# A change to a kernel

A Trainium2 kernel in raw Bass. Each change is traced through the code before it is run; then its result is given, and at the end why.

## The inputs

From the reference program:

~~~python
kernel_name = 'mk_xattn_seq_d1_seqx_r2_9f31bb'
~~~

The reference program's inputs, by name, type and shape:

~~~text
x: float32 [16, 512, 512]
ctx_1024: float32 [16, 512, 512]
L0_xattn_wq: float32 [512, 512]
L0_xattn_wk: float32 [512, 512]
L0_xattn_wv: float32 [512, 512]
L0_xattn_bq: float32 [512]
L0_xattn_bk: float32 [512]
L0_xattn_bv: float32 [512]
L0_xattn_wo: float32 [512, 512]
L0_xattn_bo: float32 [512]
L0_xattn_ln1_g: float32 [512]
L0_xattn_ln1_b: float32 [512]
L0_xattn_ln2_g: float32 [512]
L0_xattn_ln2_b: float32 [512]
L0_xattn_w1: float32 [512, 2048]
L0_xattn_b1: float32 [2048]
L0_xattn_w2: float32 [2048, 512]
L0_xattn_b2: float32 [512]
~~~

## The kernel

This version passes the check below. Parts that the changes do not touch are left out, as marked.

~~~python
from contextlib import ExitStack
import concourse.bass as bass
from concourse import mybir
from concourse.alu_op_type import AluOpType as ALU
ACT = mybir.ActivationFunctionType
F32 = mybir.dt.float32
F32R = mybir.dt.float32r
BF16 = mybir.dt.bfloat16
P = 128
EPS = 1e-5
MASKED = 3.0e38
HEADS = 16
BANKS_S = 2
BANKS_D = 3
SLOTS_S = 4
LAG = 3
POS = [0, 1, 3, 2]
def tile_of(k):
    if k < 4:
        return 0, k, (0, 1)
    return 1, (k - 4) // 2, (2 + (k - 4) % 2,)
ACT_MOVES = (5, 9, 11)
def act_moves(k):
    return k in ACT_MOVES
def stage_a(nc, x, ctxT, wq, wk, wv, wo, vecs, bo, x1):
    B, S, D = x.shape
    HD = D // HEADS
    KT = D // P
    QT = S // P
    NG = HEADS // 4
    TG = 12
    TB = NG * TG
    SCALE = float(HD) ** -0.5
    HALF = D // 2
    COUNT = {"X": 4, "Q": 12, "K": 12, "V": 24, "R": 4, "O": 12, "B": 4}
    PRO = ["X0", "X1", "X2", "X3", "Q0", "K0", "V0a"]
    BESIDE = [
        [("B", {0: 4}), ("Q1", {0: 6, 1: 6}), ("K1", {2: 6, 3: 6}), ("R", {5: 4}), ("V1a", {6: 8, 7: 8, 8: 8}), ("O0", {10: 6, 11: 6})],
        [("Q2", {0: 6, 1: 6}), ("K2", {2: 6, 3: 6}), ("R", {4: 4}), ("O1", {5: 12}), ("O2", {7: 12}), ("O3", {8: 6, 9: 6}), ("V0b", {10: 12, 11: 12})],
        [("Q3", {0: 6, 1: 6}), ("K3", {2: 6, 3: 6}), ("R", {4: 4}), ("V1b", {5: 12, 6: 12}), ("X0", {7: 4}), ("X1", {8: 4}), ("X2", {9: 4}), ("X3", {10: 4})],
        [("Q0", {0: 6, 1: 6}), ("K0", {2: 6, 3: 6}), ("R", {4: 4}), ("V0a", {6: 8, 7: 4, 8: 4, 9: 4, 10: 4})],
    ]
    TAIL = [("R", {5: 4}), ("O0", {8: 12}), ("O1", {9: 12}), ("O2", {10: 12}), ("O3", {11: 12})]
    R_AT, PV1_AT, PV0_AT, O_PROD_AT, O_HIGH_AT, O_HIGH_LATE = 4, 5, 9, 6, 7, 10
    STATS_AT, NORMALISE_AT = (1, 3, 4, 4), (5, 6, 6, 7)
    def beside(groups, first, last):
        steps = [[] for _ in range(TG * len(groups))]
        for g, jobs in enumerate(groups):
            for job, at in jobs:
                if job == "R" and first and g == 0 or job == "B" and not first or job[0] == "O" and first:
                    continue
                if last and (job[0] == "X" or job in ("Q0", "K0", "V0a")):
                    continue
                done = 0
                for k, n in at.items():
                    steps[TG * g + k].append((job, done, done + n))
                    done += n
                assert done == COUNT[job[0]]
        return steps
    assert B > 2
    with ExitStack() as ctx:
        def sb(name, shape, dt=F32):
            return ctx.enter_context(nc.sbuf_tensor(name, shape, dt))
        def pb(name):
            return ctx.enter_context(nc.psum_tensor(name, [P, 512], F32))
        def sem(name):
            return ctx.enter_context(nc.semaphore(name))
        w_hi = [sb(f"{n}_hi", [P, KT, D], F32R) for n in ("wq", "wk", "wv", "wo")]
        w_lo = [sb(f"{n}_lo", [P, KT, D], F32R) for n in ("wq", "wk", "wv", "wo")]
        vec = sb("vec", [P, 5, 4])
        bqs = sb("bqs", [P, NG])
        bo_row = sb("bo_row", [P, D])
        xt = sb("xt", [P, QT, D])
        xnT_hi = sb("xnT_hi", [P, KT, S], F32R)
        xnT_lo = sb("xnT_lo", [P, KT, S], F32R)
        c_raw = sb("c_raw", [P, 2, S])
        cT_hi = sb("cT_hi", [P, KT, S], F32R)
        cT_lo = sb("cT_lo", [P, KT, S], F32R)
        st_hi = sb("st_hi", [P, 2, S], F32R)
        st_lo = sb("st_lo", [P, 2, S], F32R)
        stack = sb("stack", [P, 2, 2, 4, S], F32R)
        v_sb = sb("v_sb", [P, QT, D])
        sm = sb("sm", [P, SLOTS_S, 512])
        pT = sb("pT", [P, 4, 1280])
        rT = sb("rT", [P, 512])
        oT_hi = sb("oT_hi", [P, NG, S], F32R)
        oT_lo = sb("oT_lo", [P, NG, S], F32R)
        mask = sb("mask", [P, 512], BF16)
        ident = sb("ident", [P, P])
        mins = sb("mins", [P, 2, 16])
        sums = sb("sums", [P, 2, 16])
        recips = sb("recips", [P, 2, 16])
        stats = sb("stats", [P, QT, 6])
        mv = sb("mv", [P, QT, 2])
        ve = sb("ve", [P, QT])
        rstd = sb("rstd", [P, QT])
        nhalf = sb("nhalf", [P, QT])
        pT_flat = pT[:].rearrange("p a b -> p (a b)")
        raw = [pT_flat[:, 0:KT * D], pT_flat[:, KT * D:2 * KT * D], sm[:].rearrange("p t n -> p (t n)"),
               pT_flat[:, 0:KT * D]]
        assert SLOTS_S * 512 == KT * D
        wq_scaled = v_sb[:].rearrange("p t n -> p (t n)")
        bvx = rT[:].rearrange("p (t m) -> p t m", t=KT)
        bank_s = [pb(f"bank_s{i}") for i in range(BANKS_S)]
        bank_t = [pb(f"bank_t{i}") for i in range(2)]
        bank_v = pb("bank_v")
        bank_d = [pb(f"bank_d{i}") for i in range(BANKS_D)]
        vec_in, bo_in = sem("vec_in"), sem("bo_in")
        raw_in = [sem(f"raw_in{i}") for i in range(4)]
        x_in, res_in, stored = sem("x_in"), sem("res_in"), sem("stored")
        c_in = [sem(f"c_in{i}") for i in range(2)]
        stacked = sem("stacked")
        carriers = sem("carriers")
        ready = sem("ready")
        consts, bias_mm, scaled, w_hi_done, w_lo_done, wo_lo_done, bvx_ok, bias_ok = (
            sem(n) for n in ("consts", "bias_mm", "scaled", "w_hi_done", "w_lo_done", "wo_lo_done", "bvx_ok", "bias_ok"))
        scored, masked, probs, transposed, pv_done = (
            sem(n) for n in ("scored", "masked", "probs", "transposed", "pv_done"))
        moved = [sem(f"moved{i}") for i in range(2)]
        recip_ok, rexp_ok, o_prod, oT_hi_ok, oT_done = (
            sem(n) for n in ("recip_ok", "rexp_ok", "o_prod", "oT_hi_ok", "oT_done"))
        dense = sem("dense")
        d_free = [sem(f"d_free{i}") for i in range(BANKS_D)]
        qk_hi, x_hi = sem("qk_hi"), sem("x_hi")
        bn_ok, mv_ok, ve_ok, rstd_ok, xn_ok, c_hi_ok, c_done, res_ok = (
            sem(n) for n in ("bn_ok", "mv_ok", "ve_ok", "rstd_ok", "xn_ok", "c_hi_ok", "c_done", "res_ok"))
        def jobs_of(steps):
            order, ends = [], {}
            for n, slot in enumerate(steps):
                for job, first, _ in slot:
                    if first == 0:
                        order.append((job, n // TG))
                    ends[job, n // TG] = n
            return order, ends
        class Iteration:
            def __init__(self, b, start, steps, per_batch=0, first=False, last=False, tail=False):
                self.b, self.start, self.steps, self.per_batch = b, start, steps, per_batch
                self.first, self.last, self.tail = first, last, tail
                self.order, self.ends = jobs_of(steps)
            def place(self, job, g):
                if g < 0:
                    return {"V0a": -1}[job]
                return self.order.index((job, g))
            def bank(self, job, g):
                return (self.start + self.place(job, g)) % BANKS_D
            def done(self, job, g):
                return self.b * self.per_batch + (self.start + self.place(job, g) + 1)
            def bank_wait(self, job, g):
                return self.b * (self.per_batch // BANKS_D) + ((self.start + self.place(job, g)) // BANKS_D + 1)
            def bank_read(self, job, g):
                return self.b * (self.per_batch // BANKS_D) + ((self.start + self.place(job, g)) // BANKS_D + 2)
            def ended(self, n):
                return [job for job, at in self.ends.items() if at == n]
        def count(steps):
            return len(jobs_of(steps)[0])
        pro = Iteration(0, 0, [[(job, 0, COUNT[job[0]])] for job in PRO], first=True)
        first_plan, mid_plan, last_plan = (beside(BESIDE, *ends) for ends in ((True, False), (False, False), (False, True)))
        PER = count(mid_plan)
        assert PER % BANKS_D == 0
        mid_start = len(PRO) + count(first_plan)
        def over_batches(eng, body):
            body(Iteration(0, len(PRO), first_plan, first=True))
            with eng.Fori(1, B - 1) as b:
                body(Iteration(b, mid_start - PER, mid_plan, per_batch=PER))
            last_start = mid_start + (B - 2) * PER
            body(Iteration(B - 1, last_start, last_plan, last=True))
            body(Iteration(B, last_start + count(last_plan), beside([TAIL], False, False), tail=True))
        x_v = x.rearrange("b (t p) d -> b p t d", p=P)
        x1_v = x1.rearrange("b (t p) d -> b p t d", p=P)
        c_v = ctxT.rearrange("b (t p) s -> b p t s", p=P)
        block = ctx.enter_context(nc.Block())
        @block.sync
        def _(sp):
            def one(view, b):
                return view[bass.ds(b, 1)].rearrange("o p t d -> p (o t) d")
            def load_c(m, fb):
                sp.dma_start(c_raw[:, fb % 2, :], one(c_v, m)[:, fb, :]).then_inc(c_in[fb % 2], 16)
            def stack_parts(it, w, job, g, par, G):
                def copy(part, src):
                    sp.dma_start(stack[32 * part:32 * part + 32, par, w, :, :].bitcast(F32),
                                 src[:, w, :].bitcast(F32)).then_inc(stacked, 16)
                sp.wait_ge(qk_hi, G * 2 + (w + 1))
                for part in ((0, 1), (0, 2))[w]:
                    copy(part, st_hi)
                sp.wait_ge(d_free[it.bank(job, g)], it.bank_read(job, g))
                copy(2 - w, st_lo)
            sp.sem_inc(stored, 16)
            sp.dma_start(vec[:], vecs).then_inc(vec_in, 16)
            sp.dma_start(xt[:], one(x_v, 0)).then_inc(x_in, 16)
            def load_weight(i):
                sp.dma_start(raw[i].rearrange("p (t n) -> p t n", t=KT),
                             (wq, wk, wv, wo)[i].rearrange("(t p) n -> p t n", p=P)).then_inc(raw_in[i], 16)
            load_weight(0)
            load_c(0, 0)
            load_c(0, 1)
            load_weight(1)
            load_weight(2)
            sp.dma_start(bo_row[:], bo.partition_broadcast(P)).then_inc(bo_in, 16)
            sp.wait_ge(c_done, 1)
            load_c(0, 2)
            sp.wait_ge(c_done, 2)
            load_c(0, 3)
            sp.wait_ge(scaled, KT)
            sp.wait_ge(bias_mm, 1)
            load_weight(3)
            for w, job in enumerate(("Q0", "K0")):
                stack_parts(pro, w, job, 0, 0, 0)
            def stacks(it, g):
                if g > 0:
                    sp.wait_ge(scored, it.b * TB + TG * g)
                    sp.sem_inc(carriers, 1)
                elif not it.first:
                    sp.wait_ge(scored, it.b * TB)
                    sp.sem_inc(carriers, 1)
                for w, name in enumerate("QK"):
                    stack_parts(it, w, f"{name}{(g + 1) % NG}", g, (g + 1) % 2, it.b * NG + (g + 1))
            def store(it, t):
                g = 0 if it.tail or t == 0 else 1
                sp.wait_ge(d_free[it.bank(f"O{t}", g)], it.bank_read(f"O{t}", g))
                sp.dma_start(one(x1_v, it.b - 1)[:, t, :], xt[:, t, :]).then_inc(stored, 16)
            def body(it):
                b = it.b
                if it.tail:
                    for t in range(QT):
                        store(it, t)
                    return
                if not it.last:
                    sp.wait_ge(c_done, b * 4 + 4)
                    load_c(b + 1, 0)
                    load_c(b + 1, 1)
                for g in range(2):
                    stacks(it, g)
                    if not it.first:
                        for t in ((0,), (1, 2, 3))[g]:
                            store(it, t)
                if it.first:
                    sp.wait_ge(dense, pro.done("X3", 0))
                else:
                    sp.wait_ge(stored, b * 64 + 16)
                if not it.last:
                    sp.dma_start(xt[:], one(x_v, b + 1)).then_inc(x_in, 16)
                stacks(it, 2)
                if not it.last:
                    sp.wait_ge(c_done, b * 4 + 5)
                    load_c(b + 1, 2)
                    sp.wait_ge(c_done, b * 4 + 6)
                    load_c(b + 1, 3)
                    sp.wait_ge(dense, it.done("X3", 2))
                sp.dma_start(xt[:], one(x_v, b)).then_inc(res_in, 16)
                if not it.last:
                    stacks(it, 3)
            over_batches(sp, body)
            sp.wait_ge(stored, 64 * B + 16)
        @block.tensor
        def _(pe):
            def split_product(out, lh, ll, rh, rl, first, last):
                pe.matmul(out, lh, rh, start=first, stop=False)
                pe.matmul(out, lh, rl, start=False, stop=False)
                return pe.matmul(out, ll, rh, start=False, stop=last)
            def dense_step(it, job, g, i, j):
                kind, bank = job[0], bank_d[it.bank(job, g)]
                if i == 0:
                    pe.wait_ge(d_free[it.bank(job, g)], it.bank_wait(job, g))
                if kind == "X":
                    t, m = int(job[1]), (0 if it is pro else it.b + 1)
                    pe.wait_ge(xn_ok, m * QT + (t + 1))
                    for f in range(KT):
                        mm = pe.transpose(bank[:, P * f:P * f + P], xt[:, t, P * f:P * f + P], ident[:])
                elif kind == "B":
                    pe.wait_ge(bvx_ok, 1)
                    pe.wait_ge(raw_in[3], 16)
                    for kt in range(KT):
                        mm = pe.matmul(bank[:], bvx[:, kt, :], raw[3][:, D * kt:D * kt + D],
                                       start=(kt == 0), stop=(kt == KT - 1))
                elif kind == "R":
                    pe.wait_ge(rexp_ok, it.b * NG + g)
                    for c in range(QT):
                        mm = pe.transpose(bank[:, P * c:P * c + P],
                                          rT[:, P * c:P * c + P], ident[:])
                else:
                    t = int(job[1])
                    if i == 0 and job == "O0" and not it.tail:
                        pe.wait_ge(wo_lo_done, 1)
                    if i == 0 and job == "O0":
                        pe.wait_ge(oT_done, it.b * NG + 1)
                    if i == 0 and job == "Q0":
                        for m in range(QT - BANKS_D, QT):
                            x, xg = f"X{m}", 0 if it is pro else 2
                            pe.wait_ge(d_free[it.bank(x, xg)], it.bank_read(x, xg))
                    for n in range(i, j):
                        tile, at = divmod(n, 12)
                        kt, part = divmod(at, 3)
                        if job == "K0" and part == 0:
                            pe.wait_ge(c_done, (0 if it is pro else it.b * 4 + 4) + (kt + 1))
                        cols, out = slice(P * t, P * t + P), bank[:]
                        if kind == "Q":
                            left, right, rows = w_of[0], xnT, slice(0, S)
                        elif kind == "K":
                            left, right, rows = w_of[1], cT, slice(0, S)
                        elif kind == "V":
                            left, right = cT, w_of[2]
                            cols = slice(P * (2 * t + tile), P * (2 * t + tile) + P)
                            rows = slice(HALF * "ab".index(job[2]), HALF * "ab".index(job[2]) + HALF)
                            out = bank[:, HALF * tile:HALF * tile + HALF]
                        else:
                            left, right, rows = oT, w_of[3], slice(0, D)
                            cols = slice(P * POS[t], P * POS[t] + P)
                        mm = pe.matmul(out, left[part // 2][:, kt, cols], right[part % 2][:, kt, rows],
                                       start=(at == 0), stop=(at == 11))
                if j == COUNT[kind]:
                    mm.then_inc(dense, 1)
            def score(it, n):
                g, k = divmod(n, TG)
                _, r, qts = tile_of(k)
                if k == 0:
                    pe.wait_ge(stacked, it.b * (96 * NG) + 96 * (g + 1))
                pe.wait_ge(masked, it.b * TB + (n + 1))
                off = 0
                for qt in qts:
                    w = P * (qt + 1)
                    mm = pe.matmul(bank_s[n % BANKS_S][:, off:off + w], stack[0:96, g % 2, 0, r, P * qt:P * qt + P],
                                   stack[0:96, g % 2, 1, r, 0:w], start=True, stop=True)
                    off += w
                mm.then_inc(scored, 1)
            def p_transpose(it, n):
                k = n % TG
                _, r, qts = tile_of(k)
                pe.wait_ge(probs, it.b * TB + (n + 1))
                pe.wait_ge(moved[n % 2], it.b * (TB // 2) + (n // 2 + 1))
                for c in range(sum(qt + 1 for qt in qts)):
                    mm = pe.transpose(bank_t[n % 2][:, P * c:P * c + P], sm[:, n % SLOTS_S, P * c:P * c + P], ident[:])
                mm.then_inc(transposed, 1)
            def pv(it, g, pair):
                last_tile = TG * g + (3 if pair == 0 else 11)
                for i in range(2):
                    pe.wait_ge(moved[i], it.b * (TB // 2) + ((last_tile + 1) // 2 + 1))
                if pair == 0:
                    pe.wait_ge(o_prod, it.b * NG + (g + 1))
                if g in (0, 2):
                    name = f"V{pair}{'ab'[g // 2]}"
                    at = {"V0a": -1, "V1a": 0, "V0b": 1, "V1b": 2}[name]
                    pe.wait_ge(d_free[it.bank(name, at)], it.bank_read(name, at))
                if pair == 0:
                    parts = [(0, 0, 256, 0), (1, 256, 128, 128)]
                else:
                    parts = [(0, 384, 256, 256), (1, 640, 256, 256), (2, 896, 256, 256), (3, 1152, 128, 256)]
                for j, at, w, to in parts:
                    for r in range(4):
                        h = 4 * (g % NG) + r
                        mm = pe.matmul(bank_v[32 * r:32 * r + 32, to:to + w], v_sb[:, j, HD * h:HD * h + HD],
                                       pT[:, r, at:at + w], start=(j == 0), stop=(j == len(parts) - 1),
                                       skip_group_check=True)
                mm.then_inc(pv_done, 1)
            w_of = list(zip(w_hi, w_lo))
            xnT, cT, oT = (xnT_hi, xnT_lo), (cT_hi, cT_lo), (oT_hi, oT_lo)
            pe.sem_inc(transposed, SLOTS_S)
            pe.sem_inc(pv_done, 2)
            pe.wait_ge(consts, 1)
            for job in PRO:
                if job == "Q0":
                    pe.wait_ge(vec_in, 16)
                    pe.wait_ge(raw_in[0], 16)
                    for g in range(NG):
                        for kt in range(KT):
                            mm = pe.matmul(bank_s[0][:, g:g + 1], raw[0][:, D * kt + P * g:D * kt + P * g + P],
                                           vec[:, 1, kt:kt + 1], start=(kt == 0), stop=(kt == KT - 1))
                    mm.then_inc(bias_mm, 1)
                    pe.wait_ge(w_lo_done, 1)
                if job == "K0":
                    pe.wait_ge(w_lo_done, 2)
                if job == "V0a":
                    pe.wait_ge(w_lo_done, 3)
                dense_step(pro, job, 0, 0, COUNT[job[0]])
            def body(it):
                for n, steps in enumerate(it.steps):
                    g, k = divmod(n, TG)
                    if not it.tail:
                        score(it, n)
                    for job, i, j in steps:
                        dense_step(it, job, g, i, j)
                    if k == PV1_AT and not (it.first and g == 0):
                        pv(it, g - 1, 1)
                    if k == PV0_AT and not it.tail:
                        pv(it, g, 0)
                    if n >= LAG and not it.tail or n < LAG and not it.first:
                        p_transpose(it, n - LAG)
            over_batches(pe, body)
        def move_tile(eng, copy, it, n):
            g, k = divmod(n, TG)
            pair, r, qts = tile_of(k)
            eng.wait_ge(transposed, it.b * TB + (n + 1 + SLOTS_S))
            eng.wait_ge(pv_done, it.b * (2 * NG) + (2 * g + pair + 1))
            bank = bank_t[n % 2]
            if pair == 0:
                out, src = pT[:, r, 0:384], bank[:, 0:384]
            else:
                qt = qts[0]
                first = 0 if qt == 3 else P
                out = pT[:, r, 384:1280].rearrange("p (c q) -> p c q", q=P)[:, first // P::2, :]
                src = bank[:, 0:P * (qt + 1)].rearrange("p (c q) -> p c q", q=P)
            copy(out, src).then_inc(moved[n % 2], 1)
        @block.vector
        def _(dve):
            V = nc.vector
            def layer_norm_stats(m, t):
                if t == 0:
                    dve.wait_ge(x_in, m * 16 + 16)
                V.bn_stats(stats[:, t, :], xt[:, t, :]).then_inc(bn_ok, 1)
                if t < QT - 1:
                    return
                for t in range(QT):
                    dve.wait_ge(bn_ok, m * QT + (t + 1))
                    dve.sem_inc(carriers, 1)
                    V.bn_aggr(mv[:, t, :], stats[:, t, :]).then_inc(mv_ok, 1)
                dve.wait_ge(mv_ok, m * QT + QT)
                V.tensor_scalar(ve[:], mv[:, :, 1], EPS, None, ALU.add).then_inc(ve_ok, 1)
            def normalise(m, t):
                if t == 0:
                    dve.wait_ge(rstd_ok, m + 1)
                V.tensor_scalar(xt[:, t, :], xt[:, t, :], mv[:, t, 0:1], rstd[:, t:t + 1],
                                ALU.subtract, ALU.mult).then_inc(xn_ok, 1)
            def x_low(it, job, g, m):
                t = int(job[1])
                dve.wait_ge(x_hi, m * QT + (t + 1))
                cols = slice(P * t, P * t + P)
                V.tensor_tensor(xnT_lo[:, :, cols], bank_d[it.bank(job, g)][:].rearrange("p (f c) -> p f c", f=KT),
                                xnT_hi[:, :, cols].bitcast(F32), ALU.subtract).then_inc(d_free[it.bank(job, g)], 1)
            def qk_low(it, job, g, G):
                w, hg, bank = "QK".index(job[0]), int(job[1]), it.bank(job, g)
                dve.wait_ge(qk_hi, G * 2 + (w + 1))
                bias = bqs[:, hg:hg + 1] if w == 0 else vec[:, 3, hg:hg + 1]
                V.scalar_tensor_tensor(st_lo[:, w, :], bank_d[bank][:], bias, st_hi[:, w, :].bitcast(F32),
                                       ALU.add, ALU.subtract).then_inc(d_free[bank], 1)
            def mask_and_max(it, n):
                g, k = divmod(n, TG)
                _, r, qts = tile_of(k)
                dve.wait_ge(scored, it.b * TB + (n + 1))
                dve.wait_ge(transposed, it.b * TB + (n + 1))
                dve.sem_inc(carriers, 1)
                off = 0
                for qt in qts:
                    w = P * (qt + 1)
                    c = 4 * POS[qt] + r
                    op = V.tensor_tensor_reduce(sm[:, n % SLOTS_S, off:off + w], bank_s[n % BANKS_S][:, off:off + w],
                                                mask[:, 512 - w:512], 1.0, 0.0, ALU.add, ALU.min,
                                                mins[:, g % 2, c:c + 1])
                    off += w
                op.then_inc(masked, 1)
            def o_product(it, g):
                dve.wait_ge(d_free[it.bank("R", g + 1)], it.bank_read("R", g + 1))
                dve.wait_ge(pv_done, it.b * (2 * NG) + (2 * g + 4))
                V.tensor_tensor(rT[:], bank_v[:], rT[:], ALU.mult).then_inc(o_prod, 1)
            dve.sem_inc(masked, BANKS_S)
            dve.sem_inc(o_prod, 1)
            for i in range(2):
                dve.sem_inc(moved[i], 1)
            for i in range(BANKS_D):
                dve.sem_inc(d_free[i], 1)
            dve.wait_ge(vec_in, 16)
            V.tensor_copy(bvx, vec[:, 4, :].unsqueeze(2).to_broadcast([P, KT, P])).then_inc(bvx_ok, 1)
            for t in range(QT):
                layer_norm_stats(0, t)
            dve.wait_ge(raw_in[0], 16)
            for kt in range(KT):
                V.tensor_scalar(wq_scaled[:, D * kt:D * kt + D], raw[0][:, D * kt:D * kt + D],
                                vec[:, 0, kt:kt + 1], -SCALE, ALU.mult, ALU.mult).then_inc(scaled, 1)
            for t in range(QT):
                normalise(0, t)
            def weight_low(i, done):
                dve.wait_ge(w_hi_done, i + 1)
                V.tensor_tensor(w_lo[i][:].rearrange("p t n -> p (t n)"), raw[i] if i else wq_scaled,
                                w_hi[i][:].rearrange("p t n -> p (t n)").bitcast(F32),
                                ALU.subtract).then_inc(done, 1)
            weight_low(0, w_lo_done)
            for t in range(QT):
                x_low(pro, f"X{t}", 0, 0)
            dve.wait_ge(bias_mm, 1)
            V.tensor_tensor(bqs[:], bank_s[0][:, 0:NG], vec[:, 2, :], ALU.add).then_inc(bias_ok, 1)
            dve.wait_ge(bias_ok, 1)
            V.tensor_scalar(bqs[:], bqs[:], -SCALE, None, ALU.mult).then_inc(scaled, 1)
            weight_low(1, w_lo_done)
            dve.wait_ge(scaled, KT + 1)
            qk_low(pro, "Q0", 0, 0)
            weight_low(2, w_lo_done)
            qk_low(pro, "K0", 0, 0)
            weight_low(3, wo_lo_done)
            dve.wait_ge(consts, 2)
            def body(it):
                for n in range(len(it.steps) + it.tail):
                    g, k = divmod(n, TG)
                    if not it.tail:
                        mask_and_max(it, n)
                    if (n > LAG and not it.tail or n <= LAG and not it.first) and not act_moves((n - LAG - 1) % TG):
                        move_tile(dve, V.tensor_copy, it, n - LAG - 1)
                    beside_previous = g < NG and not (it.first and g == 0) and n < len(it.steps)
                    if k == 1 and beside_previous:
                        dve.wait_ge(probs, it.b * TB + TG * g)
                        V.reciprocal(recips[:, (g - 1) % 2, :], sums[:, (g - 1) % 2, :]).then_inc(recip_ok, 1)
                    if k == O_PROD_AT and beside_previous:
                        o_product(it, g - 1)
                    if not it.last and not it.tail and g == 2:
                        for t in range(QT):
                            if k == STATS_AT[t]:
                                layer_norm_stats(it.b + 1, t)
                        for t in range(QT):
                            if k == NORMALISE_AT[t]:
                                normalise(it.b + 1, t)
                    for job, jg in it.ended(n - 1):
                        if job[0] == "X":
                            x_low(it, job, jg, it.b + 1)
                        if job[0] in "QK":
                            qk_low(it, job, jg, it.b * NG + (jg + 1))
                    for job, jg in it.ended(n):
                        if job == "B":
                            dve.wait_ge(dense, it.done(job, jg))
                            dve.wait_ge(bo_in, 16)
                            V.tensor_tensor(bo_row[:], bank_d[it.bank(job, jg)][:], bo_row[:],
                                            ALU.add).then_inc(d_free[it.bank(job, jg)], 1)
                        if job[0] == "O":
                            t, bank = int(job[1]), it.bank(job, jg)
                            dve.wait_ge(dense, it.done(job, jg))
                            dve.wait_ge(res_ok, it.b * QT + (t + 1 - QT))
                            V.tensor_tensor(xt[:, t, :], bank_d[bank][:], xt[:, t, :],
                                            ALU.add).then_inc(d_free[bank], 1)
            over_batches(dve, body)
        @block.scalar
        def _(act):
            A = nc.scalar
            def x_high(it, job, g):
                t = int(job[1])
                act.wait_ge(dense, it.done(job, g))
                A.copy(xnT_hi[:, :, P * t:P * t + P],
                       bank_d[it.bank(job, g)][:].rearrange("p (f c) -> p f c", f=KT)).then_inc(x_hi, 1)
            def qk_high(it, job, g, G):
                w, hg, bank = "QK".index(job[0]), int(job[1]), it.bank(job, g)
                act.wait_ge(dense, it.done(job, g))
                if it is not pro:
                    act.wait_ge(stacked, G * 96)
                bias = bqs[:, hg:hg + 1] if w == 0 else vec[:, 3, hg:hg + 1]
                A.activation(st_hi[:, w, :], bank_d[bank][:], ACT.Identity, bias=bias,
                             scale=1.0).then_inc(qk_hi, 1)
            def v_copy(it, job, g):
                t, half, bank = int(job[1]), "ab".index(job[2]), it.bank(job, g)
                act.wait_ge(dense, it.done(job, g))
                ahead = 1 if g == NG - 1 else 0
                if not (it.first and not ahead):
                    act.wait_ge(pv_done, it.b * (2 * NG) + (2 * NG * (ahead - 1) + 4 * half + 6))
                A.copy(v_sb[:, 2 * t:2 * t + 2, HALF * half:HALF * half + HALF],
                       bank_d[bank][:].rearrange("p (t c) -> p t c", t=2)).then_inc(d_free[bank], 1)
# ... lines 550 to 562 left out
            def r_copy(it, g):
                bank = it.bank("R", g + 1)
                act.wait_ge(dense, it.done("R", g + 1))
                A.copy(rT[:], bank_d[bank][:]).then_inc(d_free[bank], 1)
            def o_high(it, g):
                act.wait_ge(o_prod, it.b * NG + (g + 2))
                if g == 0 and not it.first:
                    act.wait_ge(dense, it.done("O3", 1))
                A.copy(oT_hi[:, g % NG, :], rT[:]).then_inc(oT_hi_ok, 1)
            def weight_high(i):
                act.wait_ge(raw_in[i], 16)
                A.copy(w_hi[i][:].rearrange("p t n -> p (t n)"), raw[i] if i else wq_scaled).then_inc(w_hi_done, 1)
# ... lines 575 to 579 left out
            act.wait_ge(scaled, KT + 1)
            qk_high(pro, "Q0", 0, 0)
            weight_high(2)
            qk_high(pro, "K0", 0, 0)
            weight_high(3)
            v_copy(pro, "V0a", 0)
            def body(it):
                for n in range(len(it.steps)):
# ... lines 588 to 606 left out
        def _(pool):
            G_ = nc.gpsimd
            def context(m, fb):
                pool.wait_ge(c_in[fb % 2], m * 32 + 16 * (fb // 2 + 1))
                pool.sem_inc(carriers, 1)
                G_.tensor_copy(cT_hi[:, fb, :], c_raw[:, fb % 2, :]).then_inc(c_hi_ok, 1)
                pool.wait_ge(c_hi_ok, m * 4 + (fb + 1))
                G_.tensor_tensor(out=cT_lo[:, fb, :], in0=c_raw[:, fb % 2, :], in1=cT_hi[:, fb, :].bitcast(F32),
                                 op=ALU.subtract).then_inc(c_done, 1)
            def inverse_root(m):
                pool.wait_ge(ve_ok, m + 1)
                G_.tensor_tensor(out=rstd[:], in0=ve[:], in1=nhalf[:], op=ALU.pow).then_inc(rstd_ok, 1)
            def expand(it, g):
                pool.wait_ge(recip_ok, it.b * NG + (g + 1))
                pool.wait_ge(oT_done, it.b * NG + (g + 1))
                pool.sem_inc(carriers, 1)
                G_.tensor_copy(rT[:].rearrange("p (c r d) -> p c r d", c=4, r=4), recips[:, g % 2, :].rearrange("p (c r) -> p c r", c=4).unsqueeze(3)
                               .to_broadcast([P, 4, 4, HD])).then_inc(rexp_ok, 1)
            def o_low(it, g):
                pool.wait_ge(oT_hi_ok, it.b * NG + (g + 1))
                G_.tensor_tensor(out=oT_lo[:, g % NG, :], in0=rT[:], in1=oT_hi[:, g % NG, :].bitcast(F32),
                                 op=ALU.subtract).then_inc(oT_done, 1)
# ... lines 629 to 642 left out
            def body(it):
# ... lines 644 to 654 left out
                if not it.last:
                    pool.wait_ge(dense, it.done("V1b", 2))
                    for fb in range(KT):
                        context(it.b + 1, fb)
# ... lines 659 to 667 left out
def stage_b(nc, x1, w1, w2, vecs, b2, out):
    B, S, D = x1.shape
    F = w1.shape[1]
    KT = D // P
    FT = F // P
    QT = S // P
    WC = F // 512
    FC = FT // WC
    RING_H = 4
    with ExitStack() as ctx:
        def sb(name, shape, dt=F32):
            return ctx.enter_context(nc.sbuf_tensor(name, shape, dt))
        def pb(name):
            return ctx.enter_context(nc.psum_tensor(name, [P, 512], F32))
        def sem(name):
            return ctx.enter_context(nc.semaphore(name))
# ... lines 684 to 722 left out
        def over_chunks(eng, body):
            body(0, True, False)
            with eng.Fori(1, B - 1) as c:
                body(c, False, False)
            body(B - 1, False, True)
# ... lines 728 to 730 left out
            def one(view, b):
                return view[bass.ds(b, 1)].rearrange("o p t d -> p (o t) d")
# ... lines 733 to 745 left out
            def body(c, first, last):
                sp.wait_ge(stored, c * 64 + 16)
                sp.dma_start(xr[:], one(x_v, c)).then_inc(xr_in, 16)
                if not last:
                    sp.wait_ge(x_t, c * QT + QT)
                    sp.dma_start(xn[:], one(x_v, c + 1)).then_inc(xn_in, 16)
                for t in range(QT):
                    sp.wait_ge(summed, c * QT + (t + 5))
                    sp.dma_start(one(out_v, c)[:, t, :], xr[:, t, :]).then_inc(stored, 16)
# ... lines 755 to 757 left out
        def _(pe):
            def split_product(o, lh, ll, rh, rl, first, last):
                pe.matmul(o, lh, rh, start=first, stop=False)
                pe.matmul(o, lh, rl, start=False, stop=False)
                return pe.matmul(o, ll, rh, start=False, stop=last)
            def x_transpose(m, t):
                pe.wait_ge(xn_ok, m * QT + (t + 1))
                pe.wait_ge(hT_ok, m * QT + (t + 1))
                for f in range(KT):
                    mm = pe.transpose(bank_x[t % 2][:, P * f:P * f + P], xn[:, t, P * f:P * f + P], ident[:])
                mm.then_inc(x_t, 1)
            def hidden(c, f):
                if f == 0:
                    pe.wait_ge(hT_ok, c * QT + (QT + 2))
                pe.wait_ge(gelu, c * FT + (f + 1))
                cols = slice(P * f, P * f + P)
                for kt in range(KT):
                    mm = split_product(bank_f[f % 2][:], w1_hi[:, kt, cols], w1_lo[:, kt, cols],
                                       hT_hi[:, kt, :], hT_lo[:, kt, :], kt == 0, kt == KT - 1)
                mm.then_inc(ffn1, 1)
            def output(c, f):
                pe.wait_ge(g_ok, c * FT + (f + 3))
                for t in range(QT):
                    if f == 0:
                        pe.wait_ge(summed, c * QT + (t + 1))
                    cols = slice(P * t, P * t + P)
                    mm = split_product(bank_o[t][:], g_hi[:, f % RING_H, cols], g_lo[:, f % RING_H, cols],
                                       w2_hi[:, f, :], w2_lo[:, f, :], f == 0, f == FT - 1)
                mm.then_inc(ffn2, 1)
            def bias_product(wc, bank):
                pe.wait_ge(raw_in[0], 16 * (wc + 1))
                for f in range(FC):
                    for kt in range(KT):
                        mm = pe.matmul(bank[:, f:f + 1], raw[:, 0, kt, P * f:P * f + P],
                                       vec[:, KT + kt:KT + kt + 1], start=(kt == 0), stop=(kt == KT - 1))
                mm.then_inc(b1_mm, 1)
# ... lines 794 to 799 left out
            def body(c, first, last):
                for f in range(FT):
                    wc, at = divmod(f, FC)
                    if first and at == 0:
                        pe.wait_ge(w1_ok, wc + 1)
                    if f == 0 and first:
                        pe.wait_ge(b1_ok, 1)
                    hidden(c, f)
                    if first and at == 0 and wc < WC - 1:
                        bias_product(wc + 1, bank_b[wc + 1])
                    if f >= 2:
# ... lines 811 to 822 left out
        def _(dve):
            V = nc.vector
            def layer_norm_stats(m):
                dve.wait_ge(xn_in, m * 16 + 16)
                for t in range(QT):
                    V.bn_stats(stats[:, t, :], xn[:, t, :]).then_inc(bn_ok, 1)
                for t in range(QT):
                    dve.wait_ge(bn_ok, m * QT + (t + 1))
                    dve.sem_inc(carriers, 1)
                    V.bn_aggr(mv[:, t, :], stats[:, t, :]).then_inc(mv_ok, 1)
                dve.wait_ge(mv_ok, m * QT + QT)
                V.tensor_scalar(ve[:], mv[:, :, 1], EPS, None, ALU.add).then_inc(ve_ok, 1)
            def normalise(m, t):
                if t == 0:
                    dve.wait_ge(rstd_ok, m + 1)
                V.tensor_scalar(xn[:, t, :], xn[:, t, :], mv[:, t, 0:1], rstd[:, t:t + 1],
                                ALU.subtract, ALU.mult).then_inc(xn_ok, 1)
            def x_low(m, t):
                dve.wait_ge(hT_hi_ok, m * QT + (t + 1))
                cols = slice(P * t, P * t + P)
                V.tensor_tensor(hT_lo[:, :, cols], bank_x[t % 2][:].rearrange("p (f c) -> p f c", f=KT),
                                hT_hi[:, :, cols].bitcast(F32), ALU.subtract).then_inc(hT_ok, 1)
            def split_gelu(c, f):
                dve.wait_ge(gelu, c * FT + (f + 3))
                dve.wait_ge(ffn2, c * FT + (f + 1))
                V.tensor_copy(g_hi[:, f % RING_H, :], g_sb[:, f % 2, :]).then_inc(g_hi_ok, 1)
                dve.wait_ge(g_hi_ok, c * FT + (f + 1))
                V.tensor_tensor(g_lo[:, f % RING_H, :], g_sb[:, f % 2, :], g_hi[:, f % RING_H, :].bitcast(F32),
                                ALU.subtract).then_inc(g_ok, 1)
# ... lines 852 to 856 left out
            def scale_w1(wc):
                dve.wait_ge(b1_mm, wc + 1)
                V.tensor_tensor(b1s[:, FC * wc:FC * wc + FC], bank_b[wc][:, 0:FC],
                                vec[:, 2 * KT + FC * wc:2 * KT + FC * wc + FC], ALU.add).then_inc(b1_ok, 1)
                for kt in range(KT):
                    V.tensor_scalar(raw[:, 0, kt, :], raw[:, 0, kt, :], vec[:, kt:kt + 1], None,
                                    ALU.mult).then_inc(scaled, 1)
            def w1_low(wc):
                dve.wait_ge(w1_hi_ok, wc + 1)
                fs = slice(512 * wc, 512 * wc + 512)
                V.tensor_tensor(w1_lo[:, :, fs], raw[:, 0, :, :], w1_hi[:, :, fs].bitcast(F32),
                                ALU.subtract).then_inc(w1_ok, 1)
# ... lines 869 to 874 left out
            def body(c, first, last):
                for f in range(FT):
                    split_gelu(c, f)
                    wc, at = divmod(f, FC)
                    if first and wc < WC - 1:
                        if at == 0:
                            scale_w1(wc + 1)
                        if at == 1:
                            w1_low(wc + 1)
                    if not last:
# ... lines 885 to 898 left out
        def _(act):
            A = nc.scalar
            def x_high(m, t):
                act.wait_ge(x_t, m * QT + (t + 1))
                A.copy(hT_hi[:, :, P * t:P * t + P],
                       bank_x[t % 2][:].rearrange("p (f c) -> p f c", f=KT)).then_inc(hT_hi_ok, 1)
            def w1_high(wc):
                act.wait_ge(scaled, KT * (wc + 1))
                A.copy(w1_hi[:, :, 512 * wc:512 * wc + 512], raw[:, 0, :, :]).then_inc(w1_hi_ok, 1)
            def w2_high(wc):
                act.wait_ge(raw_in[1], 16 * (wc + 1))
                A.copy(w2_hi[:, FC * wc:FC * wc + FC, :], raw[:, 1, :, :]).then_inc(w2_hi_ok, 1)
# ... lines 911 to 915 left out
            def body(c, first, last):
                for f in range(FT):
# ... lines 918 to 921 left out
                    A.activation(g_sb[:, f % 2, :], bank_f[f % 2][:], ACT.Gelu, bias=b1s[:, f:f + 1],
                                 scale=1.0).then_inc(gelu, 1)
                    wc, at = divmod(f, FC)
                    if first and wc < WC - 1:
                        if at == 1:
                            w1_high(wc + 1)
                        if at == 2:
                            w2_high(wc + 1)
                if not last:
# ... lines 931 to 934 left out
        def _(pool):
            G_ = nc.gpsimd
            def inverse_root(m):
                pool.wait_ge(ve_ok, m + 1)
                G_.tensor_tensor(out=rstd[:], in0=ve[:], in1=nhalf[:], op=ALU.pow).then_inc(rstd_ok, 1)
# ... lines 940 to 946 left out
            def w2_low(wc):
                pool.wait_ge(w2_hi_ok, wc + 1)
                fs = slice(FC * wc, FC * wc + FC)
                G_.tensor_tensor(out=w2_lo[:, fs, :], in0=raw[:, 1, :, :], in1=w2_hi[:, fs, :].bitcast(F32),
                                 op=ALU.subtract).then_inc(w2_ok, 1)
            def body(c, first, last):
                if first:
                    for wc in range(WC):
                        w2_low(wc)
                    inverse_root(1)
                pool.wait_ge(xr_in, c * 16 + 16)
                for t in range(QT):
                    G_.tensor_tensor(out=xr[:, t, :], in0=xr[:, t, :], in1=b2_row[:], op=ALU.add).then_inc(xr_ok, 1)
                if not last and not first:
                    inverse_root(c + 1)
            over_chunks(pool, body)
def build(nc, x, ctxT, wq, wk, wv, wo, vecs_a, bo, w1, w2, vecs_b, b2, out):
    x1 = nc.dram_tensor("x1_scratch", tuple(x.shape), F32).ap()
    stage_a(nc, x, ctxT, wq, wk, wv, wo, vecs_a, bo, x1)
    stage_b(nc, x1, w1, w2, vecs_b, b2, out)
def kernel(x, ctx_1024, **w):
# ... lines 968 to 971 left out
    D = x.shape[-1]
    def by_columns(v):
        return np.asarray(v).reshape(-1, P).T
    def feature_major(v):
        return v.reshape(*v.shape[:-1], HEADS // 4, 4, D // HEADS).swapaxes(-1, -2).reshape(v.shape)
# ... lines 977 to 993 left out
    args = [nc.dram_tensor(k, v.shape, mybir.dt.from_np(v.dtype), kind="ExternalInput").ap()
            for k, v in arrays.items()]
    out = nc.dram_tensor("out", x.shape, F32, kind="ExternalOutput").ap()
# ... lines 997 to 1000 left out
~~~

## The check

Each version is built for the chip and then run in the instruction-level simulator with its race detector on. The run must end, and the outputs must be finite and agree with the reference within bounds. A version can fail by a data race, a semaphore race, a deadlock, NaN or inf, wrong values, a read of memory that it has not written, or a refusal by the build. The simulator fills memory that was never written with NaN and refuses most reads of bytes that still belong to an earlier tile. The race detector takes semaphore waits and drains, with what follows from them, as order. Queue order serves between TensorE's matmuls and transposes, except in the row-tile case below; on another engine it does not order a compute instruction's write after an earlier compute instruction's read, whatever the distance. It also counts as data races, when nothing orders them, two engines on one PSUM bank and 32-partition quadrant, reads included; two matmuls from different row tiles of one tiling mode into one bank and quadrant; and two Pool instructions in which different Q7 cores both read or both write the same 16 partitions, the cores being counted from each operand's start partition. A wait on an engine's compute instruction covers its earlier compute instructions. Most reads of SBUF or PSUM bytes last written under another tensor's name are refused, padding included.

## Change 1, to the kernel above

~~~diff
--- before.py
+++ after.py
@@ -36,9 +36,9 @@
     PRO = ["X0", "X1", "X2", "X3", "Q0", "K0", "V0a"]
     BESIDE = [
         [("B", {0: 4}), ("Q1", {0: 6, 1: 6}), ("K1", {2: 6, 3: 6}), ("R", {5: 4}), ("V1a", {6: 8, 7: 8, 8: 8}), ("O0", {10: 6, 11: 6})],
-        [("Q2", {0: 6, 1: 6}), ("K2", {2: 6, 3: 6}), ("R", {4: 4}), ("O1", {5: 12}), ("O2", {7: 12}), ("O3", {8: 6, 9: 6}), ("V0b", {10: 12, 11: 12})],
-        [("Q3", {0: 6, 1: 6}), ("K3", {2: 6, 3: 6}), ("R", {4: 4}), ("V1b", {5: 12, 6: 12}), ("X0", {7: 4}), ("X1", {8: 4}), ("X2", {9: 4}), ("X3", {10: 4})],
-        [("Q0", {0: 6, 1: 6}), ("K0", {2: 6, 3: 6}), ("R", {4: 4}), ("V0a", {6: 8, 7: 4, 8: 4, 9: 4, 10: 4})],
+        [("Q2", {0: 6, 1: 6}), ("K2", {2: 6, 3: 6}), ("R", {4: 4}), ("O1", {5: 12}), ("O2", {7: 12}), ("O3", {8: 6, 9: 6})],
+        [("Q3", {0: 6, 1: 6}), ("K3", {2: 6, 3: 6}), ("R", {4: 4}), ("V0b", {5: 12, 6: 12}), ("V1b", {7: 8, 8: 8, 9: 8}), ("X0", {7: 4}), ("X1", {8: 4}), ("X2", {9: 4}), ("X3", {10: 4})],
+        [("Q0", {0: 6, 1: 6}), ("R", {4: 4}), ("K0", {4: 6, 5: 6}), ("V0a", {7: 8, 8: 4, 9: 4, 10: 4, 11: 4})],
     ]
     TAIL = [("R", {5: 4}), ("O0", {8: 12}), ("O1", {9: 12}), ("O2", {10: 12}), ("O3", {11: 12})]
     R_AT, PV1_AT, PV0_AT, O_PROD_AT, O_HIGH_AT, O_HIGH_LATE = 4, 5, 9, 6, 7, 10
@@ -338,7 +338,7 @@
                     pe.wait_ge(o_prod, it.b * NG + (g + 1))
                 if g in (0, 2):
                     name = f"V{pair}{'ab'[g // 2]}"
-                    at = {"V0a": -1, "V1a": 0, "V0b": 1, "V1b": 2}[name]
+                    at = {"V0a": -1, "V1a": 0, "V0b": 2, "V1b": 2}[name]
                     pe.wait_ge(d_free[it.bank(name, at)], it.bank_read(name, at))
                 if pair == 0:
                     parts = [(0, 0, 256, 0), (1, 256, 128, 128)]
~~~

### Trace

1. The hunks.
 - `BESIDE[1]` loses V0b.
 - `BESIDE[2]` gets V0b at steps 5 and 6, V1b at 7, 8 and 9, and keeps X0 to X3 at 7 to 10.
 - `BESIDE[3]` moves K0 to steps 4 and 5, listed after R, and V0a to 7 to 11.
 - `pv` looks V0b up in group 2.
 - These touch `bank_d`, `d_free`, `dense`, `cT_hi`/`cT_lo`, `v_sb` and `st_hi`/`st_lo`.

2. Counts. V0b is 12+12=24, V1b 8+8+8=24, V0a 8+4·4=24, K0 6+6=12, so the assert in `beside` holds. The mid plan has 5+6+9+4=24 jobs, as before (5+7+8+4), so `PER % BANKS_D == 0` holds. The build has no objection here.

3. Is V0b ready for its first reader? `pv(it, 2, 0)` runs at k=9 and waits for `d_free` at `bank_read("V0b", 2)`. V0b finishes at k=6. Its `v_copy` waits for `pv_done` 8b+(-8+4+6)=8b+2, which with the initial 2 means all 8b products of earlier batches. The lookup in group 2 matches `order`, so this closes.

4. Group 3. At step 4 R is listed before K0, so the order is Q0, R, K0, V0a. R completes before K0 starts and K0 ends at 5. V0a is still the last job, so `place("V0a", -1)` giving -1 stays true. K0 waits per kt for `c_done` at 4b+4+kt+1. V0a's copy waits for `pv_done` 8b+6, met once groups 0 and 1 have finished both pairs (the last at group 2, k=5). Nothing breaks.

5. Group 2. `jobs_of` appends a job when `first == 0`, giving Q3, K3, R, V0b, V1b, X0, X1, X2, X3. Let D be `dense` after V0b. `done` then yields V1b D+1, X0 D+2, X1 D+3, X2 D+4, X3 D+5. But `mm.then_inc(dense, 1)` fires only when `j == COUNT[kind]`. In PE order X0 finishes at step 7 (D+1), X1 at step 8 (D+2), V1b at step 9 (D+3), X2 at step 9 (D+4), X3 at step 10 (D+5). `done` assumes that jobs finish in start order, and here V1b does not.

6. Does this hang? `x_high` of X0 waits for D+2, supplied by X1 at step 8. X1 needs V0b's bank freed, already copied, and score 8, which needs mask 6. `x_high` of X1 waits for D+3, supplied by V1b at step 9. X2 takes V1b's bank (three places later) and follows V1b's last matmul in PE order; it then needs `v_copy` of V1b. No cycle appears in the printed lines.

7. Can `v_copy` of V1b read early? Its wait, D+1, is met by X0. If ScalarE handles ended jobs step by step, `x_high` of X1 has already waited for D+3, which includes V1b, so that read would be covered. The scalar `body` is partly left out, so this stays unsettled.

8. The other user of that number is Pool: `pool.wait_ge(dense, it.done("V1b", 2))`, then `context(it.b + 1, fb)`. The wait guards `cT_hi`/`cT_lo` against V1b's reads. It now passes at D+1, after X0 in step 7, when only matmuls 0 to 7 of V1b were issued. Matmuls 8 to 15 (step 8) and 16 to 23 (step 9) still read `left[part // 2][:, kt, cols]` with left = cT. Matmuls 12 to 23 are tile 1 and start again at kt=0.

9. Does another wait hold Pool? `context` waits for `c_in`. The loads of fb 0 and 1 for b+1 are issued at the start of SP's body after `c_done` 4b+4, so they are long landed. `G_.tensor_copy(cT_hi[:, 0, :], ...)` then writes while PE reads cT_hi kt=0 for V1b. Later blocks need `c_done` and a DMA, with no tie to PE. Pool lines before the `if` are left out; group 1's expand and `o_low` could precede it, but those hang on O-product work near k=6 and 7, not on step 9. The first batch already has this, at b=0; the last plan drops X and is clean.

10. SP's wait on `done("X3", 2)` is D+5, with all five jobs finished, so that one remains right. The Q0 waits on X banks also resolve to places that agree with `order`.

11. Weighing: the counts and banks hold and no deadlock shows. The certain fault in the printed lines is the `dense` threshold for V1b being reached by X0, which lets Pool overwrite the context of batch 0 with that of batch 1 under V1b's matmuls. Wrong values could follow, but the race detector should report the unordered write and read first. The forecast is a data race on `cT_hi`.

Verdict before the run: it fails with a data race (chance of passing: 4 in 100).

### Result

The version failed with a data race.

~~~text
RaceCondition: Single-core race (core 0)
WRITE(cT_hi) without proper synchronization with prior op READ(cT_hi) which is PE instruction #418, but this WRITE is only synchronized with PE instructions through #408.
Prior Instruction I-943 :  PE Matmult out=[dt.float32@bank_d0_set+256:[[512, 128], [1, 256]]] in=[dt.float32r@wv_lo_set+256:[[2048, 128], [1, 256]], dt.float32r@cT_hi_set+384:[[2048, 128], [1, 128]]] start_tensor_calc=False stop_tensor_calc=False tile_size=(128, 128) tile_position=(0, 0) 
Current Instruction I-5315 :  PL TensorCopy out=[dt.float32r@cT_hi_set:[[2048, 128], [1, 512]]] in=[dt.float32@c_raw_set:[[1024, 128], [1, 512]]]  update:S[c_hi_ok]++1
~~~

## Trying a fix

Steps 5 and 8 found it. Prior I-943 is a V1b matmul: `cT_hi+384` is tile 1's columns 384 to 511, output column 256 `HALF`. Current I-5315 is Pool's `context` copy, released after X0's count. Making V1b finish before X0 at step 7 restores `done` for Pool and `v_copy` alike.

~~~diff
--- before.py
+++ after.py
@@ -38,5 +38,5 @@
         [("B", {0: 4}), ("Q1", {0: 6, 1: 6}), ("K1", {2: 6, 3: 6}), ("R", {5: 4}), ("V1a", {6: 8, 7: 8, 8: 8}), ("O0", {10: 6, 11: 6})],
         [("Q2", {0: 6, 1: 6}), ("K2", {2: 6, 3: 6}), ("R", {4: 4}), ("O1", {5: 12}), ("O2", {7: 12}), ("O3", {8: 6, 9: 6})],
-        [("Q3", {0: 6, 1: 6}), ("K3", {2: 6, 3: 6}), ("R", {4: 4}), ("V0b", {5: 12, 6: 12}), ("V1b", {7: 8, 8: 8, 9: 8}), ("X0", {7: 4}), ("X1", {8: 4}), ("X2", {9: 4}), ("X3", {10: 4})],
+        [("Q3", {0: 6, 1: 6}), ("K3", {2: 6, 3: 6}), ("R", {4: 4}), ("V0b", {5: 12, 6: 12}), ("V1b", {7: 24}), ("X0", {7: 4}), ("X1", {8: 4}), ("X2", {9: 4}), ("X3", {10: 4})],
         [("Q0", {0: 6, 1: 6}), ("R", {4: 4}), ("K0", {4: 6, 5: 6}), ("V0a", {7: 8, 8: 4, 9: 4, 10: 4, 11: 4})],
     ]
~~~

All 24 V1b matmuls now precede X0 within step 7, so D+1 means V1b and the Pool wait covers every old context read. Job order, counts and banks stay. The main risk is hidden in group 3: V0a now ends at step 11, and if the left-out scalar loop handles jobs ended at n - 1, its copy is never issued and a deadlock follows. Chance of passing: 58 in 100.

The patched version passed the check.

The run confirms that the patched plan satisfies every wait, and it was not run on a chip. The patch cures the fault. It keeps V0b's move and the later K0 and V0a, and gives up only V1b's spread over steps 7, 8 and 9. The deadlock risk that the forecast drew from the left-out scalar loop, a guess, did not come about. An assert that jobs finish in start order would guard `done` in all plans.

## Why change 1 failed

`jobs_of` enters a job at its first matmul, while `dense` counts last matmuls, so `done` is sure to cover its job only where jobs finish in the order in which they start. That rule is in the code. Before the change, V1b filled steps 5 and 6, ahead of X0 in step 7.

On a chip, the Trainium skill's architecture page says, engines run in parallel and unsynchronised access to the same memory is a real hazard. V1b could read the next batch's context (not run).

The trace in hindsight. The forecast was right. Steps 5 and 8 decided it. The thresholds D+1 to D+5, the mid count 5+6+9+4=24, `v_copy`'s 8b+2 and 8b+6, and the bank reuse three places later all recount correctly. One detail in step 9 is false: the loads of blocks 2 and 3 are not without a tie to PE, because SP issues them after `stacks(it, 2)`, which waits for `scored` and for the Q3 and K3 copies. Those waits cover PE work before V1b starts, so the verdict does not change. Step 7 stayed open because the scalar `body` is partly left out. In step 9, the words that Pool's unseen work hangs "near k=6 and 7, not on step 9" were a guess; the failing run shows that no such work ordered Pool's write after V1b. Step 6's finding of no hang is tested by neither run: the first stopped at the race, and the patched version no longer spreads V1b. Step 4's reading of group 3, which the patch leaves as change 1 has it, agrees with the pass.

To carry over. When a schedule change spreads a job over several steps, check whether a job started later finishes earlier. If semaphore thresholds are computed from start order but increments come at the end, every wait on the overtaken job through a semaphore that both jobs raise, as `dense` here, can be met by the other one.
